# Issue order of the tensor and vector engines in the gated FFN prologue and first chunk, and of the vector engine in the fp8 FFN round

A Trainium2 kernel in raw Bass, reviewed for correctness before it was run.

## The reference

~~~python
import numpy as np
import jax
import jax.numpy as jnp
def _softmax(x, axis=-1):
    return jax.nn.softmax(x, axis=axis)
def _gelu(x):
    return jax.nn.gelu(x, approximate=True)
def _silu(x):
    return jax.nn.silu(x)
def _sigmoid(x):
    return jax.nn.sigmoid(x)
def _layernorm(x, axis=-1, eps=1e-05):
    m = jnp.mean(x, axis=axis, keepdims=True)
    v = jnp.var(x, axis=axis, keepdims=True)
    return (x - m) / jnp.sqrt(v + eps)
def _scatter_add(tgt, idx, src, axis=0):
    return tgt.at[idx].add(src)
def _segment_sum(src, seg, n):
    return jax.ops.segment_sum(src, seg, n)
kernel_name = 'mk_xattn_ffn_d2_seqx_r4_37b101'
def setup_inputs(seed: int=0):
    np.random.seed(seed)
    _w = jnp.asarray
    def _rec_inputs():
        import jax
        import jax.numpy as jnp
        _rk = jax.random.key(seed)
        x = 0.0001212 + 1 * jax.random.normal(jax.random.fold_in(_rk, 1), (8, 256, 1024), jnp.float32)
        _lenS = 256 - jax.random.randint(jax.random.fold_in(_rk, 7), (8,), 0, max(1, 256 // 4) + 1, jnp.int32)
        _lenS2 = 256 - jax.random.randint(jax.random.fold_in(_rk, 8), (8,), 0, max(1, 256 // 4) + 1, jnp.int32)
        _ctx_4096P = jax.random.normal(jax.random.fold_in(_rk, 11), (8, 16, 1024), jnp.float32)
        _ctx_4096c = jax.random.dirichlet(jax.random.fold_in(_rk, 511), 0.3 * jnp.ones((16,), jnp.float32), (8, 256))
        _ctx_4096t = jnp.einsum('bsk,bkd->bsd', _ctx_4096c, _ctx_4096P)
        _ctx_4096t = _ctx_4096t * jax.lax.rsqrt(jnp.mean(jnp.square(_ctx_4096t)) + 1e-12) * 0.953939
        ctx_4096 = -0.000125008 + 0.999885 * (_ctx_4096t + 0.3 * jax.random.normal(jax.random.fold_in(_rk, 611), (8, 256, 1024), jnp.float32))
        return (x, ctx_4096)
    x, ctx_4096 = _rec_inputs()
    def _L0_xattn_setup():
        import jax, jax.numpy as jnp
        import numpy as np
        N, C, S = (16, 128, 1024)
        rng = jax.random.key(seed)
        k1, k2, k3 = jax.random.split(rng, 3)
        return {'key': jax.random.normal(k1, (N, C, S), dtype=jnp.float32), 'value': jax.random.normal(k2, (N, C, S), dtype=jnp.float32), 'query': jax.random.normal(k3, (N, C, S), dtype=jnp.float32)}
    _L0_xattn_all = _L0_xattn_setup()
    _L0_xattn_in = {k: v for k, v in _L0_xattn_all.items() if k in ()}
    del _L0_xattn_all
    def _L0_ffn_setup():
        import jax, jax.numpy as jnp
        import numpy as np
        NF4 = jnp.array([-1.0, -0.6961928009986877, -0.5250730514526367, -0.39491748809814453, -0.28444138169288635, -0.18477343022823334, -0.09105003625154495, 0.0, 0.07958029955625534, 0.16093020141124725, 0.24611230194568634, 0.33791524171829224, 0.44070982933044434, 0.5626170039176941, 0.7229568362236023, 1.0], dtype=jnp.float32)
        BLOCK = 64
        def dequant_nf4(codes, scales):
            out_dim, in_dim = codes.shape
            vals = NF4[codes].reshape(out_dim, in_dim // BLOCK, BLOCK)
            return (vals * scales[:, :, None]).reshape(out_dim, in_dim)
        key = jax.random.key(seed)
        ks = jax.random.split(key, 7)
        H, I = (1024, 2752)
        B, S = (4, 512)
        return {'x': jax.random.normal(ks[0], (B, S, H), dtype=jnp.float32), 'gate_codes': jax.random.randint(ks[1], (I, H), 0, 16, dtype=jnp.int32), 'gate_scales': jax.random.uniform(ks[2], (I, H // BLOCK), dtype=jnp.float32) * 0.02, 'up_codes': jax.random.randint(ks[3], (I, H), 0, 16, dtype=jnp.int32), 'up_scales': jax.random.uniform(ks[4], (I, H // BLOCK), dtype=jnp.float32) * 0.02, 'down_codes': jax.random.randint(ks[5], (H, I), 0, 16, dtype=jnp.int32), 'down_scales': jax.random.uniform(ks[6], (H, I // BLOCK), dtype=jnp.float32) * 0.02}
    _L0_ffn_all = _L0_ffn_setup()
    _L0_ffn_in = {k: v for k, v in _L0_ffn_all.items() if k in ('gate_codes', 'gate_scales', 'up_codes', 'up_scales', 'down_codes', 'down_scales')}
    del _L0_ffn_all
    def _L1_xattn_setup():
        import jax, jax.numpy as jnp
        import numpy as np
        import math
        EPS = 1e-05
        LAMBDA = 0.6
        def _crucial_k(C):
            f = math.floor(LAMBDA * C)
            return f + f % 2
        def _conv1d(y, w):
            return jax.lax.conv_general_dilated(y, w, window_strides=(1,), padding=((3, 3),), dimension_numbers=('NCH', 'OIH', 'NCH'))
        def _norm_active(z, gamma, beta):
            mu = jnp.mean(z, axis=(0, 2), keepdims=True)
            var = jnp.mean((z - mu) ** 2, axis=(0, 2), keepdims=True)
            zn = (z - mu) * jax.lax.rsqrt(var + EPS)
            zn = zn * gamma.reshape(1, -1, 1) + beta.reshape(1, -1, 1)
            return jax.nn.sigmoid(jax.nn.relu(zn))
        key = jax.random.key(seed)
        k1, k2, k3 = jax.random.split(key, 3)
        B, C, L = (32, 64, 1024)
        x = jax.random.normal(k1, (B, C, L), dtype=jnp.float32)
        channel_map = jax.random.normal(k2, (B, C, L), dtype=jnp.float32)
        fan_in = 2 * 7
        bound = 1.0 / math.sqrt(fan_in)
        conv_w = jax.random.uniform(k3, (1, 2, 7), jnp.float32, -bound, bound)
        bn_gamma = jnp.ones((1,), jnp.float32)
        bn_beta = jnp.zeros((1,), jnp.float32)
        return {'x': x, 'channel_map': channel_map, 'conv_w': conv_w, 'bn_gamma': bn_gamma, 'bn_beta': bn_beta}
    _L1_xattn_all = _L1_xattn_setup()
    _L1_xattn_in = {k: v for k, v in _L1_xattn_all.items() if k in ('conv_w', 'bn_gamma', 'bn_beta')}
    del _L1_xattn_all
    def _L1_ffn_setup():
        import jax, jax.numpy as jnp
        import numpy as np
        FP8 = jnp.float8_e4m3fn
        def _quant_fp8(x, scale_inv):
            return (x * scale_inv).astype(FP8)
        key = jax.random.key(seed)
        k1, k2, k3 = jax.random.split(key, 3)
        B, S, IN, OUT = (4, 512, 1024, 1024)
        inp = jax.random.normal(k1, (B, S, IN), dtype=jnp.float32)
        weight = jax.random.normal(k2, (IN, OUT), dtype=jnp.float32) * 0.02
        bias = jax.random.normal(k3, (OUT,), dtype=jnp.float32)
        input_scale = jnp.ones((1,), dtype=jnp.float32)
        weight_scale = jnp.ones((1,), dtype=jnp.float32)
        return {'inp': inp, 'weight': weight, 'bias': bias, 'input_scale': input_scale, 'weight_scale': weight_scale}
    _L1_ffn_all = _L1_ffn_setup()
    _L1_ffn_in = {k: v for k, v in _L1_ffn_all.items() if k in ('weight', 'bias', 'input_scale', 'weight_scale')}
    del _L1_ffn_all
    return {'x': x, 'ctx_4096': ctx_4096, 'L0_ffn_gate_codes': _L0_ffn_in['gate_codes'], 'L0_ffn_gate_scales': _L0_ffn_in['gate_scales'], 'L0_ffn_up_codes': _L0_ffn_in['up_codes'], 'L0_ffn_up_scales': _L0_ffn_in['up_scales'], 'L0_ffn_down_codes': _L0_ffn_in['down_codes'], 'L0_ffn_down_scales': _L0_ffn_in['down_scales'], 'L1_xattn_conv_w': _L1_xattn_in['conv_w'], 'L1_xattn_bn_gamma': _L1_xattn_in['bn_gamma'], 'L1_xattn_bn_beta': _L1_xattn_in['bn_beta'], 'L1_ffn_weight': _L1_ffn_in['weight'], 'L1_ffn_bias': _L1_ffn_in['bias'], 'L1_ffn_input_scale': _L1_ffn_in['input_scale'], 'L1_ffn_weight_scale': _L1_ffn_in['weight_scale']}
def reference(x, ctx_4096, L0_ffn_gate_codes, L0_ffn_gate_scales, L0_ffn_up_codes, L0_ffn_up_scales, L0_ffn_down_codes, L0_ffn_down_scales, L1_xattn_conv_w, L1_xattn_bn_gamma, L1_xattn_bn_beta, L1_ffn_weight, L1_ffn_bias, L1_ffn_input_scale, L1_ffn_weight_scale):
    import jax
    import jax.numpy as jnp
    def _L0_xattn_ref(key, value, query):
        import jax, jax.numpy as jnp
        import numpy as np
        N, C, S = (16, 128, 1024)
        KC = key.shape[1]
        sim = jnp.einsum('ncs,nds->ncd', key, query) * KC ** (-0.5)
        sim = jax.nn.softmax(sim, axis=1)
        context = jnp.einsum('ncd,nds->ncs', sim, value)
        return context
    def _L0_ffn_ref(x, gate_codes, gate_scales, up_codes, up_scales, down_codes, down_scales):
        import jax, jax.numpy as jnp
        import numpy as np
        NF4 = jnp.array([-1.0, -0.6961928009986877, -0.5250730514526367, -0.39491748809814453, -0.28444138169288635, -0.18477343022823334, -0.09105003625154495, 0.0, 0.07958029955625534, 0.16093020141124725, 0.24611230194568634, 0.33791524171829224, 0.44070982933044434, 0.5626170039176941, 0.7229568362236023, 1.0], dtype=jnp.float32)
        BLOCK = 64
        def dequant_nf4(codes, scales):
            out_dim, in_dim = codes.shape
            vals = NF4[codes].reshape(out_dim, in_dim // BLOCK, BLOCK)
            return (vals * scales[:, :, None]).reshape(out_dim, in_dim)
        Wg = dequant_nf4(gate_codes, gate_scales)
        Wu = dequant_nf4(up_codes, up_scales)
        Wd = dequant_nf4(down_codes, down_scales)
        gate = jnp.einsum('bsh,ih->bsi', x, Wg)
        up = jnp.einsum('bsh,ih->bsi', x, Wu)
        inter = jax.nn.silu(gate) * up
        return jnp.einsum('bsi,hi->bsh', inter, Wd)
    def _L1_xattn_ref(x, channel_map, conv_w, bn_gamma, bn_beta):
        import jax, jax.numpy as jnp
        import numpy as np
        import math
        EPS = 1e-05
        LAMBDA = 0.6
        def _crucial_k(C):
            f = math.floor(LAMBDA * C)
            return f + f % 2
        def _conv1d(y, w):
            return jax.lax.conv_general_dilated(y, w, window_strides=(1,), padding=((3, 3),), dimension_numbers=('NCH', 'OIH', 'NCH'))
        def _norm_active(z, gamma, beta):
            mu = jnp.mean(z, axis=(0, 2), keepdims=True)
            var = jnp.mean((z - mu) ** 2, axis=(0, 2), keepdims=True)
            zn = (z - mu) * jax.lax.rsqrt(var + EPS)
            zn = zn * gamma.reshape(1, -1, 1) + beta.reshape(1, -1, 1)
            return jax.nn.sigmoid(jax.nn.relu(zn))
        B, C, L = x.shape
        k = _crucial_k(C)
        cm = jnp.moveaxis(channel_map, 1, 2)
        _, topk_idx = jax.lax.top_k(cm, k)
        b_idx = jnp.arange(B)[:, None, None]
        l_idx = jnp.arange(L)[None, :, None]
        mask = jnp.zeros((B, L, C), x.dtype).at[b_idx, l_idx, topk_idx].set(1.0)
        crucial_channels = jnp.moveaxis(mask, 2, 1)
        subcrucial_channels = 1.0 - crucial_channels
        crucial_features = crucial_channels * x
        subcrucial_features = subcrucial_channels * x
        c_max = jnp.max(crucial_features, axis=1, keepdims=True)
        c_avg = jnp.mean(crucial_features, axis=1, keepdims=True) * (C / k)
        s_max = jnp.max(subcrucial_features, axis=1, keepdims=True)
        s_avg = jnp.mean(subcrucial_features, axis=1, keepdims=True) * (C / (C - k))
        crucial_x = jnp.concatenate([c_max, c_avg], axis=1)
        subcrucial_x = jnp.concatenate([s_max, s_avg], axis=1)
        A_S1 = _norm_active(_conv1d(crucial_x, conv_w), bn_gamma, bn_beta)
        A_S2 = _norm_active(_conv1d(subcrucial_x, conv_w), bn_gamma, bn_beta)
        return crucial_features * A_S1 + subcrucial_features * A_S2
    def _L1_ffn_ref(inp, weight, bias, input_scale, weight_scale):
        import jax, jax.numpy as jnp
        import numpy as np
        FP8 = jnp.float8_e4m3fn
        def _quant_fp8(x, scale_inv):
            return (x * scale_inv).astype(FP8)
        in_features = weight.shape[0]
        lead = inp.shape[:-1]
        x = inp.reshape(-1, in_features)
        x_q = _quant_fp8(x, 1.0 / input_scale)
        w_q = _quant_fp8(weight, 1.0 / weight_scale)
        acc = jnp.einsum('ni,io->no', x_q.astype(jnp.float32), w_q.astype(jnp.float32))
        out = acc * (input_scale * weight_scale) + bias
        return out.reshape(*lead, out.shape[-1])
    x = x + _L0_xattn_ref(ctx_4096, ctx_4096, _layernorm(x, axis=-1))
    x = x + _L0_ffn_ref(_layernorm(x, axis=-1), L0_ffn_gate_codes, L0_ffn_gate_scales, L0_ffn_up_codes, L0_ffn_up_scales, L0_ffn_down_codes, L0_ffn_down_scales)
    x = x + _L1_xattn_ref(_layernorm(x, axis=-1), ctx_4096, L1_xattn_conv_w, L1_xattn_bn_gamma, L1_xattn_bn_beta)
    x = x + _L1_ffn_ref(_layernorm(x, axis=-1), L1_ffn_weight, L1_ffn_bias, L1_ffn_input_scale, L1_ffn_weight_scale)
    return x
_drawn_inputs = setup_inputs
def setup_inputs(seed=0):
    import zlib
    import numpy as np
    out = dict(_drawn_inputs(seed))
    spreads = {}
    factors = {'L0_ffn_gate_scales': 8.0, 'L0_ffn_up_scales': 8.0, 'L0_ffn_down_scales': 8.0}
    for name, (base, spread) in spreads.items():
        noise = np.random.default_rng([zlib.crc32(name.encode()), seed]).standard_normal(out[name].shape)
        drawn = base * np.exp(spread * noise) if base else spread * noise
        out[name] = jnp.asarray(drawn.astype(out[name].dtype))
    for name, factor in factors.items():
        out[name] = (out[name] * factor).astype(out[name].dtype)
    return out
~~~

## The kernel before

This version passed the check below.

Parts that the change does not touch are left out, as marked.

~~~python
import math
from contextlib import ExitStack
import numpy as np
import concourse.bass as bass
import concourse.mybir as mybir
F32 = mybir.dt.float32
BF16 = mybir.dt.bfloat16
I32 = mybir.dt.int32
ALU = mybir.AluOpType
ACT = mybir.ActivationFunctionType
AX = mybir.AxisListType
P = 128
B, C, D = 8, 256, 1024
CT = C // P
NT = B * CT
KT = D // P
I = 2752
NB = -(-I // P)
LAST = I - (NB - 1) * P
SB = 64
HW = 512
EPS = 1e-5
TOPK = math.floor(0.6 * C) + math.floor(0.6 * C) % 2
REST = C - TOPK
ROUNDS = -(-REST // 8)
GONE = -3.0e38
EXPONENT = 0x7F800000
TO_GRID = 1.5 * 2.0 ** 20
FP8_LEAST = 2.0 ** -6
OVERFLOW = 7.4e35
LOW = [(-0.09372339397668839, 0.6533904075622559), (-0.11047609895467758, 0.7263457775115967),
       (-0.060643620789051056, 0.14096669852733612), (-0.2653747797012329, 0.132687509059906)]
HIGH = [(0.08134989440441132, -0.5712188482284546), (0.0918029323220253, -0.6719170212745667),
        (0.0301042553037405, -0.350259393453598), (0.15513597428798676, -2.1334710121154785)]
class Steps:
    def __init__(self, eng, sem, base=0):
        self.eng, self.sem, self.base, self.n = eng, sem, base, 0
    def done(self, ins):
        ins.then_inc(self.sem, 1)
        self.n += 1
    def wait(self, held=None):
        self.eng.wait_ge(self.sem, self.base + self.n)
        if held is not None:
            self.eng.sem_inc(held, 1)
def at(m, n):
    return isinstance(m, int) and m == n
def identity(nc, pool, made, sem, n):
# ... lines 48 to 51 left out
CHUNK = 2
CHUNKS = NB // CHUNK
UNITS = 6 * CHUNK
PACKED = 2 * LAST <= P
EARLY = 5
GROUPS = NT * P // HW
PASSES = ((0, 0), (0, 1), (1, 0))
TILES = B * KT
TILE_CHUNK = 6
LANE_ROUNDS = TILE_CHUNK // 2 * ROUNDS
AHEAD = ROUNDS // 2
GROUP_ROUNDS = 4
def unit(c, j):
    if j >= UNITS:
        c, j = c + 1, j - UNITS
# ... lines 67 to 76 left out
    return which, n, half, LAST if at(n, NB - 1) else P, buf
def number(c, j):
    return EARLY + UNITS * c + j
def code_slot(j):
# ... lines 81 to 94 left out
def attention(nc, x, ctx, weight, w_scale, codes_in, scales_in, ctx_t, w8_t, X, xT, codes, ident, identb):
    with ExitStack() as st:
        def sb(name, shape, dt=F32):
            return st.enter_context(nc.sbuf_tensor(name, shape, dt))
        def sem(name):
            return st.enter_context(nc.semaphore(name))
# ... lines 101 to 119 left out
        turned = [st.enter_context(nc.psum_tensor(f"a_turn{i}", [P, HW], F32)) for i in range(4)]
        scores = st.enter_context(nc.psum_tensor("a_scores", [P, CT, C], F32))
        cont = [st.enter_context(nc.psum_tensor(f"a_cont{i}", [P, HW], F32)) for i in range(2)]
# ... lines 123 to 170 left out
        def _(sp):
# ... lines 172 to 203 left out
            for which in range(2):
                sp.dma_start(gu_scale[which][:, 0:NB - 1, :],
                             scales_in[which][0:(NB - 1) * P, :].rearrange("(n p) s -> p n s", p=P)).then_inc(scale_in, 16)
                sp.dma_start(gu_scale[which][0:LAST, NB - 1, :], scales_in[which][(NB - 1) * P:I, :]).then_inc(scale_in, 16)
            sp.dma_start(dn_scale[:], scales_in[2].rearrange("(t p) s -> p t s", p=P)).then_inc(scale_in, 16)
            sp.wait_ge(kt_out, 16 * B)
# ... lines 210 to 321 left out
        def _(dve):
            def variances(n, k, var):
# ... lines 324 to 331 left out
                steps.wait()
                nc.vector.tensor_scalar(ve[:, k, :], mv[:, k, :, 1], EPS, None, ALU.add).then_inc(var, 1)
            def normed(dst, n, k, made):
                for a in range(CT):
# ... lines 336 to 343 left out
            def body(m, p, first, second):
# ... lines 345 to 379 left out
                if first:
                    dve.wait_ge(scored, m + 1)
                    steps.done(nc.vector.tensor_reduce(low[:], scores[:], AX.X, ALU.min))
                    steps.wait()
                    nc.vector.tensor_scalar(bias[:], low[:], 1.0 / math.sqrt(C), None, ALU.mult).then_inc(bias_made, 1)
                if second:
                    for f in range(4):
# ... lines 387 to 389 left out
                        nc.vector.tensor_tensor(xT[1][:, 4 * kk:4 * kk + 4, cols],
                                                turned[f][:].rearrange("p (k t) -> p k t", k=4),
                                                xT[0][:, 4 * kk:4 * kk + 4, cols], ALU.subtract).then_inc(lo_made, 1)
                if first:
                    dve.wait_ge(exped, 2 * m + 2)
# ... lines 395 to 410 left out
def gated_ffn(nc, codes_in, ctx_t, mask_t, X, xT, codes, x2_mv, identb):
    with ExitStack() as st:
        def sb(name, shape, dt=F32):
            return st.enter_context(nc.sbuf_tensor(name, shape, dt))
        def ps(name, shape, dt=F32):
            return st.enter_context(nc.psum_tensor(name, shape, dt))
        def sem(name):
            return st.enter_context(nc.semaphore(name))
# ... lines 419 to 459 left out
        def size(un):
            which, _, _, r, _ = un
            return (r, HW) if which < 2 else (P, HW * r // P)
        def chunks(eng, chunk):
            with eng.Fori(0, CHUNKS - 2) as c:
                chunk(c)
# ... lines 466 to 468 left out
        def _(sp):
# ... lines 470 to 473 left out
            for t in range(3):
                load(t, t)
            def chunk(c):
                for k in range(TILE_CHUNK):
                    t = TILE_CHUNK * c + k
# ... lines 479 to 488 left out
        def _(pool):
# ... lines 490 to 497 left out
            def pair(c, j, i):
                a, n = size(unit(c, j))
                side = (low_line, high_line)[i]
                pool.wait_ge(lined, 4 * number(c, j) + i + 1)
                nc.gpsimd.tensor_tensor(side[2][0:a, 0:n], side[2][0:a, 0:n], side[3][0:a, 0:n], ALU.add).then_inc(paired, 1)
            def difference(c, j):
# ... lines 504 to 524 left out
            for j in range(UNITS - EARLY, UNITS):
                step(-1, j)
            def chunk(c):
                for s in range(UNITS):
                    step(c, s)
                    if s < CHUNK * GROUPS:
                        b, tg = s // GROUPS, s % GROUPS
                        r = LAST if at(CHUNK * c + b, NB - 1) else P
                        cols = slice(tg * HW, (tg + 1) * HW)
                        pool.wait_ge(inner_high, CHUNK * GROUPS * c + s + 1)
                        nc.gpsimd.tensor_tensor(inner[b][1][0:r, cols], act_in[tg % 2][0:r, :], inner[b][0][0:r, cols],
                                                ALU.subtract).then_inc(inner_low, 1)
            chunks(pool, chunk)
        @block.scalar
        def _(act):
            act.sem_inc(placed, 2)
            def lines(c, j, first):
                un = unit(c, j)
                if un is None:
                    return
                a, n = size(un)
                u = number(c, j)
                slot = code_slot(j)
                if first == 2:
                    act.wait_ge(code_in[slot], 16 * (4 * c + (j + EARLY) // 3 + 1))
                for side in range(2):
                    if first == 2 and not at(u, 0):
                        act.wait_ge((paired, decoded)[side], (3, 1)[side] * u)
                    for i in (first, first + 1):
# ... lines 554 to 556 left out
            def high(c, j):
                a, n = size(unit(c, j))
                u = number(c, j)
                act.wait_ge(scaled, u + 1)
                act.wait_ge(turned, u + 1)
                nc.scalar.activation(parts[j % 2][0:a, 0, 0:n], weight[j % 2][0:a, 0:n], ACT.Copy).then_inc(high_made, 1)
            def place(c, j):
                which, n, half, r, buf = unit(c, j)
                u = number(c, j)
                act.wait_ge(turned, u + 3)
                if which < 2:
                    w, lo = (0, which * r) if r < P and PACKED else (which, 0)
                    dst = gu_w[buf][:, w, :, 4 * half:4 * half + 4, lo:lo + r]
                    src = turn_ps[j % 2][:, :, 0:4 * r].rearrange("p h (k i) -> p h k i", k=4)
                else:
                    dst = dn_w[buf][0:r, :, half * HW:(half + 1) * HW]
                    src = turn_ps[j % 2][0:r, :, :]
                nc.scalar.activation(dst, src, ACT.Copy).then_inc(placed, 1)
            def step(c, j):
                lines(c, j + 1, 2)
                if unit(c, j) is not None:
                    high(c, j)
                lines(c, j + 1, 0)
            act.wait_ge(bias_made, 1)
            for first in (2, 0):
                lines(-1, UNITS - EARLY, first)
            for j in range(UNITS - EARLY, UNITS):
                step(-1, j)
                place(-1, j)
            def chunk(c):
                for s in range(UNITS):
                    step(c, s)
                    if s < CHUNK * GROUPS:
                        b, tg = s // GROUPS, s % GROUPS
                        r = LAST if at(CHUNK * c + b, NB - 1) else P
                        g = CHUNK * GROUPS * c + s
                        act.wait_ge(gu_made, g + 1)
                        act.wait_ge(inner_low, g + 1)
                        nc.scalar.activation(act_in[tg % 2][0:r, :], gate_ps[tg % 2][0:r, :], ACT.Silu).then_inc(silu_made, 1)
                        act.wait_ge(gated, g + 3)
                        nc.scalar.activation(inner[b][0][0:r, tg * HW:(tg + 1) * HW], act_in[tg % 2][0:r, :],
                                             ACT.Copy).then_inc(inner_high, 1)
                    if unit(c, s) is not None:
                        place(c, s)
            chunks(act, chunk)
        @block.tensor
        def _(pe):
            pe.sem_inc(turned, 2)
            def turn(c, j):
                which, n, half, r, buf = unit(c, j)
                u = number(c, j)
                pe.wait_ge(low_made, u + 3)
                pe.wait_ge(placed, u + 1)
                for h in range(2):
                    for k in range(4):
                        if which < 2:
                            ins = nc.tensor.transpose(turn_ps[j % 2][:, h, k * r:(k + 1) * r],
                                                      parts[j % 2][0:r, h, k * P:(k + 1) * P], identb[0:r, 0:r])
                        else:
                            ins = nc.tensor.transpose(turn_ps[j % 2][0:r, h, k * P:(k + 1) * P],
                                                      parts[j % 2][:, h, k * r:(k + 1) * r], identb[:])
                ins.then_inc(turned, 1)
            def product(c, b, tg, which):
                r = LAST if at(CHUNK * c + b, NB - 1) else P
                rows = 2 * r if r < P and PACKED else r
                out = (gate_ps, up_ps)[which][tg % 2][0:rows, :]
                for k in range(KT):
                    for n, (wp, xp) in enumerate(PASSES):
                        ins = nc.tensor.matmul(out, gu_w[b][:, which, wp, k, 0:rows], xT[xp][:, k, tg * HW:(tg + 1) * HW],
                                               start=(k == 0 and n == 0), stop=(k == KT - 1 and n == 2))
                return ins
            first = UNITS - EARLY
            turn(-1, first)
            turn(-1, first + 1)
            pe.wait_ge(placed, number(-1, first + 1) + 3)
            for tg in range(2):
                product(0, 0, tg, 0)
                turn(-1, first + 2 + tg)
            pe.wait_ge(placed, number(-1, first + 3) + 3)
            product(0, 0, 0, 1).then_inc(gu_made, 1)
            turn(-1, first + 4)
            product(0, 0, 1, 1).then_inc(gu_made, 1)
            turn(0, 0)
            def chunk(c, done=0):
                for b in range(CHUNK):
                    r = LAST if at(CHUNK * c + b, NB - 1) else P
                    pe.wait_ge(placed, number(c, b * GROUPS - 1) + 2)
                    for tg in range(done if b == 0 else 0, GROUPS):
                        g = 2 * GROUPS * c + GROUPS * b + tg
                        pe.wait_ge(gated, g + 1)
                        if b == 0 and tg == 1:
                            pe.wait_ge(added, 2 * NT * c + 4)
                        for which in range(1 if r < P and PACKED else 2):
                            ins = product(c, b, tg, which)
                        ins.then_inc(gu_made, 1)
                        s = GROUPS * b + tg
                        for j in range(s - 1 if done else s, s if done and s < CHUNK * GROUPS - 1 else s + 1):
                            if unit(c, j) is not None:
                                turn(c, j)
                pe.wait_ge(placed, number(c, 7) + 2)
                for t in range(NT):
                    if t % 4 == 0:
                        pe.wait_ge(inner_low, 2 * GROUPS * c + GROUPS + t // 4 + 3)
                    for h in range(2):
                        o = 2 * t + h
                        if o == 2:
                            pe.wait_ge(gated, 2 * GROUPS * (c + 1) + 2)
                        pe.wait_ge(added, 2 * NT * c + o + 1)
                        for b in range(CHUNK):
                            r = LAST if at(CHUNK * c + b, NB - 1) else P
                            for n, (wp, xp) in enumerate(PASSES):
                                ins = nc.tensor.matmul(down_ps[o % 4][:], inner[b][xp][0:r, t * P:(t + 1) * P],
                                                       dn_w[b][0:r, wp, h * HW:(h + 1) * HW],
                                                       start=(b == 0 and n == 0), stop=(b == CHUNK - 1 and n == 2))
                        ins.then_inc(down_made, 1)
                    s = CHUNK * GROUPS + t // 4
                    if t % 4 == 3 and unit(c, s) is not None:
                        turn(c, s)
            chunk(0, done=2)
            with pe.Fori(1, CHUNKS - 2) as c:
                chunk(c)
            chunk(CHUNKS - 2)
            chunk(CHUNKS - 1)
        @block.vector
        def _(dve):
            def join(c, j, part):
                un = unit(c, j)
                if un is None:
                    return
                which, n, half, r, _ = un
                a, m = size(un)
                u = number(c, j)
                lo, hi = ([x[0:a, 0:m] for x in side] for side in (low_line, high_line))
                w = weight[j % 2][0:a, 0:m]
                if part == 0:
                    dve.wait_ge(lined, 4 * u + 3)
                    dve.wait_ge(low_made, u + 1)
                    nc.vector.tensor_tensor(w, lo[0], lo[1], ALU.max)
                    dve.wait_ge(lined, 4 * u + 4)
                    nc.vector.tensor_tensor(hi[0], hi[0], hi[1], ALU.max).then_inc(joined, 1)
                elif part == 1:
                    dve.wait_ge(joined, 2 * u + 1)
                    nc.vector.tensor_tensor(w, hi[0], w, ALU.subtract).then_inc(joined, 1)
                elif part == 2:
                    dve.wait_ge(joined, 2 * u + 2)
                    dve.wait_ge(paired, 3 * u + 3)
                    nc.vector.tensor_tensor(w, w, hi[2], ALU.add).then_inc(decoded, 1)
                else:
                    if which < 2:
                        scale = gu_scale[which][0:r, bass.ds(n, 1), 8 * half:8 * half + 8].rearrange("p o s -> p (o s)")
                        scale = scale.unsqueeze(2).to_broadcast([r, HW // SB, SB])
                        w = w.rearrange("p (s i) -> p s i", i=SB)
# ... lines 709 to 713 left out
                    nc.vector.tensor_tensor(w, w, scale, ALU.mult).then_inc(scaled, 1)
            steps, last = None, [0, 0]
            def turn_of(c, lane, n):
                if lane == 0:
                    k, n = 2 * (n // ROUNDS) + 1, n % ROUNDS
                else:
                    n += AHEAD
                    k, n = 2 * (n // ROUNDS), n % ROUNDS
                t = TILE_CHUNK * c + k
                return None if isinstance(t, int) and t >= TILES else (k, n)
            def find(c, n, lanes=(0, 1)):
                for lane in lanes:
                    turn = turn_of(c, lane, n)
                    if turn is None:
                        continue
                    k, m = turn
                    if m == 0:
                        dve.wait_ge(left_in[k % 3], 16 * (2 * c + k // 3 + 1))
                        dve.sem_inc(held, 1)
                    elif last[lane]:
                        dve.wait_ge(found, last[lane])
                    steps.done(nc.vector.max(best[lane][:], left[k % 3][:, ::-1]))
                    last[lane] = steps.n
            def mark(c, n, lanes=(0, 1)):
                for lane in lanes:
                    turn = turn_of(c, lane, n)
                    if turn is None:
                        continue
                    k, m = turn
                    dve.wait_ge(found, last[lane])
                    if m == ROUNDS - 1 and REST % 8:
                        steps.done(nc.vector.memset(best[lane][:, REST % 8:8], GONE))
                        steps.wait()
                    row = left[k % 3][:, ::-1]
                    steps.done(nc.vector.match_replace(row, best[lane][:], row, GONE))
                    last[lane] = steps.n
                    if m == ROUNDS - 1:
                        steps.wait()
                        dve.wait_ge(mask_out, 16 * (TILE_CHUNK * c + k + 1))
                        nc.vector.tensor_scalar(mask[:], left[k % 3][:], GONE, None, ALU.is_gt).then_inc(mask_made, 1)
            def statistics(t):
                steps.wait()
                if t < NT:
                    dve.wait_ge(added, 2 * NT * (CHUNKS - 1) + 2 * t + 6)
                    for h in range(2):
                        ins = nc.vector.bn_stats(stats[:, t % 2, h, :], X[:, t, h * HW:(h + 1) * HW])
                    steps.done(ins)
                if t > 0:
                    steps.done(nc.vector.bn_aggr(x2_mv[:, t - 1, :], stats[:, (t - 1) % 2, :, :]))
            def clear():
                steps.wait()
                dve.sem_clear(found)
                last[:] = 0, 0
            dve.sem_inc(gated, 2)
            dve.sem_inc(added, 4)
            for side, table in enumerate((LOW, HIGH)):
                for i, (_, bias) in enumerate(table):
                    ins = nc.vector.memset(line_bias[:, side, i:i + 1], bias)
            ins.then_inc(bias_made, 1)
            dve.wait_ge(scale_in, 16 * 5)
            steps = Steps(dve, found)
            n = -AHEAD
            for j in range(UNITS - EARLY, UNITS):
                for part in range(4):
                    join(-1, j, part)
                for n in range(n, min(n + 2, 0)):
                    find(0, n, (1,))
                    mark(0, n, (1,))
                n += 1
            clear()
            def chunk(c):
                nonlocal steps
                steps = Steps(dve, found)
                n = 0
                for s in range(CHUNK * GROUPS):
                    join(c, s, 0)
                    find(c, n)
                    join(c, s, 1)
                    mark(c, n)
                    join(c, s, 2)
                    find(c, n + 1)
                    join(c, s, 3)
                    mark(c, n + 1)
                    for m in range(n + 2, n + GROUP_ROUNDS):
                        find(c, m)
                        mark(c, m)
                    n += GROUP_ROUNDS
                    b, tg = s // GROUPS, s % GROUPS
                    r = LAST if at(CHUNK * c + b, NB - 1) else P
                    g = CHUNK * GROUPS * c + s
                    dve.wait_ge(silu_made, g + 1)
                    up = gate_ps[tg % 2][r:2 * r, :] if r < P and PACKED else up_ps[tg % 2][0:r, :]
                    nc.vector.tensor_tensor(act_in[tg % 2][0:r, :], act_in[tg % 2][0:r, :], up, ALU.mult).then_inc(gated, 1)
                for o in range(2 * NT):
                    s, m = CHUNK * GROUPS + o // 8, o % 8
                    t, h = o // 2, o % 2
                    piece = X[:, t, h * HW:(h + 1) * HW]
# ... lines 811 to 814 left out
                    elif n < LANE_ROUNDS:
                        if m % 2 == 0:
                            find(c, n)
                        else:
                            mark(c, n)
                            n += 1
                    if at(c, CHUNKS - 1) and h == 1 and t > 0:
                        statistics(t - 1)
                if at(c, CHUNKS - 1):
                    statistics(NT - 1)
                    statistics(NT)
                clear()
            chunks(dve, chunk)
def rows_variances(nc, dve, steps, held, X, n, stats, mv, ve, var):
    for a in range(CT):
        for h in range(2):
            ins = nc.vector.bn_stats(stats[:, a, h, :], X[:, bass.ds(CT * n + a, 1), h * HW:(h + 1) * HW])
    steps.done(ins)
    steps.wait(held)
    for a in range(CT):
        ins = nc.vector.bn_aggr(mv[:, a, :], stats[:, a, :, :])
    steps.done(ins)
    steps.wait()
    nc.vector.tensor_scalar(ve[:], mv[:, :, 1], EPS, None, ALU.add).then_inc(var, 1)
def there(b):
    return not isinstance(b, int) or 0 <= b < B
def reused(b):
    return not isinstance(b, int) or b >= 2
def pooled(nc, mask_t, conv, gamma, beta, w8_t, X, x2_mv, gates, norms, w8, mask, xn, ident):
    with ExitStack() as st:
        def sb(name, shape, dt=F32):
            return st.enter_context(nc.sbuf_tensor(name, shape, dt))
        def sem(name):
            return st.enter_context(nc.semaphore(name))
# ... lines 849 to 869 left out
        turn_ps = [st.enter_context(nc.psum_tensor(f"c_turn{i}", [P, 2, C], F32)) for i in range(4)]
        z_ps = st.enter_context(nc.psum_tensor("c_z_ps", [P, 2, TILES], F32))
        sum_ps = st.enter_context(nc.psum_tensor("c_sum_ps", [P, 2, 2], F32))
# ... lines 873 to 946 left out
        def _(act):
# ... lines 948 to 957 left out
            def place(b, p):
                if reused(b):
                    act.wait_ge(out_made, b - 1)
                for f in range(4):
                    act.wait_ge(turned, 4 * b + f + 1)
                    nc.scalar.activation(xlT[p][:, 2 * f:2 * f + 2, :], turn_ps[f][:], ACT.Copy).then_inc(placed, 1)
            def sum_out(b, p):
                act.wait_ge(out_made, b + 1)
# ... lines 966 to 987 left out
        def _(pe):
            def body(b, p):
                pe.wait_ge(normed, b + 1)
                for f in range(4):
                    if not at(b, 0):
                        pe.wait_ge(placed, 4 * b + f - 3)
                    for j in range(4):
                        k, a = 2 * f + j // 2, j % 2
# ... lines 996 to 1009 left out
            for i in range(2):
                pe.wait_ge(summed, i + 1)
                nc.tensor.matmul(sum_ps[:, i, :], ones[:], zsum[:], start=True, stop=True).then_inc(totalled, 1)
        @block.vector
        def _(dve):
            steps = Steps(dve, step)
            nc.vector.tensor_scalar(ve[:], x2_mv[:, :, 1], EPS, None, ALU.add).then_inc(var, 1)
            def taps_of(c):
                for t in range(7):
                    if t == 0:
                        steps.done(nc.vector.tensor_scalar(band[:, c, :], joint[:, t:t + 3 * P], taps[:, c, t:t + 1], None, ALU.mult))
                    else:
                        steps.wait()
                        steps.done(nc.vector.scalar_tensor_tensor(band[:, c, :], joint[:, t:t + 3 * P], taps[:, c, t:t + 1], band[:, c, :],
                                                                  ALU.mult, ALU.add))
            def rates(b, p):
                if reused(b):
                    dve.wait_ge(normed, b - 1)
# ... lines 1028 to 1041 left out
            def body(b, p):
                dve.wait_ge(placed, 4 * b + 4)
                dve.wait_ge(mask_in[p], 8 * (b - p) + 16)
                if reused(b):
# ... lines 1046 to 1087 left out
def gates_and_fp8_ffn(nc, mask_t, bias, in_scale, w_scale, out, X, gates, norms, w8, mask, xn, ident, identb):
    with ExitStack() as st:
        def sb(name, shape, dt=F32):
            return st.enter_context(nc.sbuf_tensor(name, shape, dt))
        def ps(name, shape, dt=F32):
            return st.enter_context(nc.psum_tensor(name, shape, dt))
        def sem(name):
            return st.enter_context(nc.semaphore(name))
# ... lines 1096 to 1178 left out
        def _(pool):
# ... lines 1180 to 1184 left out
            def add_gated(b, p):
                pool.wait_ge(gate_used, 4 * b + 4)
                rows = X[:, bass.ds(CT * b, CT), :]
                nc.gpsimd.tensor_tensor(rows, rows, xn[p][:], ALU.add).then_inc(x3_made, 1)
            add_gated(0, 0)
            root_of(0)
            add_gated(1, 1)
            pool.wait_ge(small_in, 48)
            def body(b, p):
# ... lines 1194 to 1199 left out
                rows = X[:, bass.ds(CT * b, CT), :]
                nc.gpsimd.tensor_tensor(rows, rows, bias_row[:].to_broadcast([P, CT, D]), ALU.add).then_inc(biased, 1)
            rounds(pool, body)
        @block.scalar
        def _(act):
# ... lines 1205 to 1236 left out
            def body(b, p):
# ... lines 1238 to 1243 left out
                for a in range(CT):
                    act.wait_ge(turned, 2 * b + a + 3)
                    nc.scalar.activation(x8T[p][:, a, :, :], turn_ps[a][:], ACT.Copy).then_inc(placed, 1)
                if reused(b):
                    act.wait_ge(backed, b)
# ... lines 1249 to 1257 left out
        def _(pe):
            def turn_gate(b, p, f):
# ... lines 1260 to 1266 left out
                ins.then_inc(gate_turned, 1)
            def turn(b, p):
                pe.wait_ge(rounded, b + 1)
                for a in range(CT):
                    if not at(b, 0):
                        pe.wait_ge(placed, 2 * b + a - 1)
                    for k in range(KT):
                        ins = nc.tensor.transpose(turn_ps[a][:, k, :], x8[p][:, a, k * P:(k + 1) * P], identb[:])
                    ins.then_inc(turned, 1)
            def multiply(b, p, o):
                a, h = o // 2, o % 2
                if h == 0:
                    pe.wait_ge(placed, 2 * b + a + 1)
                pe.wait_ge(finished, 4 * b + (4, 2, 3, 5)[o])
                for k in range(KT):
# ... lines 1282 to 1291 left out
            def body(b, p):
# ... lines 1293 to 1297 left out
                if there(b + 3):
                    for f in range(3):
                        turn_gate(b + 3, 1 - p, f)
                turn(b, p)
            rounds(pe, body)
            for o in range(4):
                multiply(B - 1, 1, o)
        @block.vector
        def _(dve):
# ... lines 1307 to 1312 left out
            def use_gate(b, p, f):
# ... lines 1314 to 1317 left out
                dve.wait_ge(gate_turned, 4 * b + f + 1)
                nc.vector.tensor_tensor(piece, piece, gate_ps[f % 3][:], ALU.mult).then_inc(gate_used, 1)
            def variances(b):
                dve.wait_ge(x3_made, b + 1)
                rows_variances(nc, dve, steps, held, X, b, stats, mv, ve, var)
            def rates(b, p):
                dve.wait_ge(root, b + 1)
                if reused(b):
                    dve.wait_ge(scaled, 2 * b - 2)
                steps.done(nc.vector.tensor_scalar(rate[p][:], rstd[:], scales[:, 2:3], None, ALU.mult))
                steps.wait()
                nc.vector.scalar_tensor_tensor(offset[p][:], mv[:, :, 0], -1.0, rate[p][:], ALU.mult, ALU.mult).then_inc(rated, 1)
            def finish(b, p, o):
                a, h = o // 2, o % 2
                if o == 0:
                    dve.wait_ge(flagged, 2 * b + 4)
                    nc.vector.tensor_scalar(back[p][:], flag[p][:], scales[:, 3:4], None, ALU.add).then_inc(backed, 1)
                    dve.wait_ge(backed, b + 2)
                    dve.wait_ge(biased, b + 1)
# ... lines 1337 to 1350 left out
            variances(0)
            dve.wait_ge(small_in, 48)
            nc.vector.tensor_tensor(scales[:, 3:4], scales[:, 0:1], scales[:, 1:2], ALU.mult)
            steps.done(nc.vector.reciprocal(scales[:, 2:3], scales[:, 0:1]))
            steps.wait()
            rates(0, 0)
            before = steps.n
            def body(b, p):
                nonlocal steps
                steps = Steps(dve, step, before + 4 * b)
                if there(b + 3):
                    take(b + 3, 1 - p)
                dve.wait_ge(scaled, 2 * b + 2)
                steps.done(nc.vector.tensor_scalar(grid[p][:].bitcast(I32), y[p][:].bitcast(I32), EXPONENT, None, ALU.bitwise_and))
                steps.wait()
                nc.vector.tensor_scalar(grid[p][:], grid[p][:], FP8_LEAST, TO_GRID, ALU.max, ALU.mult).then_inc(gridded, 1)
                if there(b + 2):
                    for f in range(3):
                        use_gate(b + 2, p, f)
                if there(b + 1):
                    variances(b + 1)
                if there(b + 2):
                    use_gate(b + 2, p, 3)
                for o in range(4):
                    if not at(b, 0):
                        finish(b - 1, 1 - p, o)
                    if o == 1:
                        dve.wait_ge(lifted, b + 1)
                        if reused(b):
                            dve.wait_ge(turned, 2 * b)
                            dve.wait_ge(flagged, 2 * b)
                        nc.vector.tensor_tensor(x8[p][:], y[p][:], grid[p][:], ALU.subtract).then_inc(rounded, 1)
                        if there(b + 1):
                            rates(b + 1, 1 - p)
            rounds(dve, body)
            for o in range(4):
                finish(B - 1, 1, o)
def program(nc, x, ctx, gate_codes, gate_scales, up_codes, up_scales, down_codes, down_scales, conv_w, gamma, beta,
            weight, bias, in_scale, w_scale, out):
    ctx_t = nc.dram_tensor("ctx_t", [B, KT, P, C], F32, kind="Internal").ap()
    w8_t = nc.dram_tensor("w8_t", [KT, P, D], BF16, kind="Internal").ap()
    mask_t = nc.dram_tensor("mask_t", [TILES, P, C], BF16, kind="Internal").ap()
    with ExitStack() as st:
        X = st.enter_context(nc.sbuf_tensor("x_rows", [P, NT, D], F32))
        ident = st.enter_context(nc.sbuf_tensor("ident", [P, P], F32))
        identb = st.enter_context(nc.sbuf_tensor("identb", [P, P], BF16))
        x2_mv = st.enter_context(nc.sbuf_tensor("x2_mv", [P, NT, 2], F32))
        with ExitStack() as ffn:
            xT = [ffn.enter_context(nc.sbuf_tensor(f"xT_{n}", [P, KT, NT * P], BF16)) for n in ("high", "low")]
            code = [ffn.enter_context(nc.sbuf_tensor(f"code{i}", [P, HW], BF16)) for i in range(3)]
            code_in = [ffn.enter_context(nc.semaphore(f"code_in{i}")) for i in range(3)]
            gu_scale = [ffn.enter_context(nc.sbuf_tensor(f"gate_up_scale{i}", [P, NB, D // SB], F32)) for i in range(2)]
            dn_scale = ffn.enter_context(nc.sbuf_tensor("down_scale", [P, KT, I // SB], F32))
            codes = code, code_in, gu_scale, dn_scale, ffn.enter_context(nc.semaphore("scale_in"))
            codes_in, scales_in = (gate_codes, up_codes, down_codes), (gate_scales, up_scales, down_scales)
            attention(nc, x, ctx, weight, w_scale, codes_in, scales_in, ctx_t, w8_t, X, xT, codes, ident, identb)
            gated_ffn(nc, codes_in, ctx_t, mask_t, X, xT, codes, x2_mv, identb)
        w8 = st.enter_context(nc.sbuf_tensor("w8", [P, KT, D], BF16))
        gates = st.enter_context(nc.sbuf_tensor("gates", [P, 2, TILES], F32))
        mask = [st.enter_context(nc.sbuf_tensor(f"mask{p}", [P, KT, C], BF16)) for p in range(2)]
        xn = [st.enter_context(nc.sbuf_tensor(f"xn{p}", [P, CT, D], F32)) for p in range(2)]
        norms = st.enter_context(nc.sbuf_tensor("norms", [P, 2, NT], F32))
        pooled(nc, mask_t, conv_w, gamma, beta, w8_t, X, x2_mv, gates, norms, w8, mask, xn, ident)
        gates_and_fp8_ffn(nc, mask_t, bias, in_scale, w_scale, out, X, gates, norms, w8, mask, xn, ident, identb)
_INS = ["x", "ctx_4096", "L0_ffn_gate_codes", "L0_ffn_gate_scales", "L0_ffn_up_codes", "L0_ffn_up_scales",
        "L0_ffn_down_codes", "L0_ffn_down_scales", "L1_xattn_conv_w", "L1_xattn_bn_gamma", "L1_xattn_bn_beta",
        "L1_ffn_weight", "L1_ffn_bias", "L1_ffn_input_scale", "L1_ffn_weight_scale"]
_OUTS = [((B, C, D), "float32")]
def kernel(**inputs):
    import numpy as _np
    import concourse.bacc as _bacc
    from concourse import mybir as _mybir
    from concourse.bass_utils import run_bass_kernel_spmd as _run
    nc = _bacc.Bacc("TRN2", target_bir_lowering=False, num_devices=1)
    arrays, args = {}, []
    for name in _INS:
        a = _np.ascontiguousarray(inputs[name])
        arrays[f"in_{name}_dram"] = a
        args.append(nc.dram_tensor(f"in_{name}_dram", a.shape, _mybir.dt.from_np(a.dtype), kind="ExternalInput").ap())
    for i, (shape, dtype) in enumerate(_OUTS):
        dt = _mybir.dt.from_np(_np.dtype(dtype))
        args.append(nc.dram_tensor(f"out_{i}_dram", shape, dt, kind="ExternalOutput").ap())
    program(nc, *args)
    r = _run(nc, [arrays], core_ids=[0])
    got = tuple(r.results[0][f"out_{i}_dram"] for i in range(len(_OUTS)))
    return got[0]
~~~

## The change

The tensor engine's special treatment of the first FFN chunk goes away. It now transposes the five early weight units and then runs every chunk, the first included, through one body driven by `chunks(pe, chunk)`, as the other engines do. The vector engine decodes the five early units back to back and only then runs the six head-start rounds of the top-k search. In the fp8 FFN, the next batch's `rates` are issued ahead of the current batch's rounding subtract, so that the scalar engine can scale the next rows sooner.

~~~diff
--- before.py
+++ after.py
@@ -615,45 +615,30 @@
                         else:
                             ins = nc.tensor.transpose(turn_ps[j % 2][0:r, h, k * P:(k + 1) * P],
                                                       parts[j % 2][:, h, k * r:(k + 1) * r], identb[:])
                 ins.then_inc(turned, 1)
-            def product(c, b, tg, which):
-                r = LAST if at(CHUNK * c + b, NB - 1) else P
-                rows = 2 * r if r < P and PACKED else r
-                out = (gate_ps, up_ps)[which][tg % 2][0:rows, :]
-                for k in range(KT):
-                    for n, (wp, xp) in enumerate(PASSES):
-                        ins = nc.tensor.matmul(out, gu_w[b][:, which, wp, k, 0:rows], xT[xp][:, k, tg * HW:(tg + 1) * HW],
-                                               start=(k == 0 and n == 0), stop=(k == KT - 1 and n == 2))
-                return ins
-            first = UNITS - EARLY
-            turn(-1, first)
-            turn(-1, first + 1)
-            pe.wait_ge(placed, number(-1, first + 1) + 3)
-            for tg in range(2):
-                product(0, 0, tg, 0)
-                turn(-1, first + 2 + tg)
-            pe.wait_ge(placed, number(-1, first + 3) + 3)
-            product(0, 0, 0, 1).then_inc(gu_made, 1)
-            turn(-1, first + 4)
-            product(0, 0, 1, 1).then_inc(gu_made, 1)
-            turn(0, 0)
-            def chunk(c, done=0):
+            for j in range(UNITS - EARLY, UNITS):
+                turn(-1, j)
+            def chunk(c):
                 for b in range(CHUNK):
                     r = LAST if at(CHUNK * c + b, NB - 1) else P
                     pe.wait_ge(placed, number(c, b * GROUPS - 1) + 2)
-                    for tg in range(done if b == 0 else 0, GROUPS):
+                    for tg in range(GROUPS):
                         g = 2 * GROUPS * c + GROUPS * b + tg
                         pe.wait_ge(gated, g + 1)
                         if b == 0 and tg == 1:
                             pe.wait_ge(added, 2 * NT * c + 4)
-                        for which in range(1 if r < P and PACKED else 2):
-                            ins = product(c, b, tg, which)
+                        packed = r < P and PACKED
+                        rows = 2 * r if packed else r
+                        for which in range(1 if packed else 2):
+                            out = (gate_ps, up_ps)[which][tg % 2][0:rows, :]
+                            for k in range(KT):
+                                for n, (wp, xp) in enumerate(PASSES):
+                                    ins = nc.tensor.matmul(out, gu_w[b][:, which, wp, k, 0:rows], xT[xp][:, k, tg * HW:(tg + 1) * HW],
+                                                           start=(k == 0 and n == 0), stop=(k == KT - 1 and n == 2))
                         ins.then_inc(gu_made, 1)
-                        s = GROUPS * b + tg
-                        for j in range(s - 1 if done else s, s if done and s < CHUNK * GROUPS - 1 else s + 1):
-                            if unit(c, j) is not None:
-                                turn(c, j)
+                        if unit(c, GROUPS * b + tg) is not None:
+                            turn(c, GROUPS * b + tg)
                 pe.wait_ge(placed, number(c, 7) + 2)
                 for t in range(NT):
                     if t % 4 == 0:
                         pe.wait_ge(inner_low, 2 * GROUPS * c + GROUPS + t // 4 + 3)
@@ -671,13 +656,9 @@
                         ins.then_inc(down_made, 1)
                     s = CHUNK * GROUPS + t // 4
                     if t % 4 == 3 and unit(c, s) is not None:
                         turn(c, s)
-            chunk(0, done=2)
-            with pe.Fori(1, CHUNKS - 2) as c:
-                chunk(c)
-            chunk(CHUNKS - 2)
-            chunk(CHUNKS - 1)
+            chunks(pe, chunk)
         @block.vector
         def _(dve):
             def join(c, j, part):
                 un = unit(c, j)
@@ -771,16 +752,14 @@
                     ins = nc.vector.memset(line_bias[:, side, i:i + 1], bias)
             ins.then_inc(bias_made, 1)
             dve.wait_ge(scale_in, 16 * 5)
             steps = Steps(dve, found)
-            n = -AHEAD
             for j in range(UNITS - EARLY, UNITS):
                 for part in range(4):
                     join(-1, j, part)
-                for n in range(n, min(n + 2, 0)):
-                    find(0, n, (1,))
-                    mark(0, n, (1,))
-                n += 1
+            for n in range(-AHEAD, 0):
+                find(0, n, (1,))
+                mark(0, n, (1,))
             clear()
             def chunk(c):
                 nonlocal steps
                 steps = Steps(dve, found)
@@ -1374,15 +1353,15 @@
                 for o in range(4):
                     if not at(b, 0):
                         finish(b - 1, 1 - p, o)
                     if o == 1:
+                        if there(b + 1):
+                            rates(b + 1, 1 - p)
                         dve.wait_ge(lifted, b + 1)
                         if reused(b):
                             dve.wait_ge(turned, 2 * b)
                             dve.wait_ge(flagged, 2 * b)
                         nc.vector.tensor_tensor(x8[p][:], y[p][:], grid[p][:], ALU.subtract).then_inc(rounded, 1)
-                        if there(b + 1):
-                            rates(b + 1, 1 - p)
             rounds(dve, body)
             for o in range(4):
                 finish(B - 1, 1, o)
 def program(nc, x, ctx, gate_codes, gate_scales, up_codes, up_scales, down_codes, down_scales, conv_w, gamma, beta,
~~~

## The check

The check is the build for the chip, then a run in the instruction-level simulator with its race detector on. The run must end, and the outputs must be finite and agree with the reference within bounds. The ways it can end:

A. it passes
B. a data race: two accesses to the same memory (SBUF, PSUM or DRAM) that nothing orders, a PSUM bank conflict among them
C. a semaphore race: a wait that different increments can meet, or an increment or clear that is not ordered with a wait and can change what the wait sees
D. deadlock or hang: instructions wait on each other for ever, whether the build finds the cycle, the simulator stops, or the run times out
E. NaN or inf turns up in an output or on the way
F. wrong values: finite, but they differ from the reference by more than the check allows
G. a read of memory that was never written or still holds another tile's data, or an access out of bounds
H. the build refuses the kernel: no space, an operand or instruction that the hardware rules do not allow, or a check of the builder such as low-precision accumulation
I. the chip stops the program with an error

## The review, before the run

Constants: NB = 22, LAST = 64, CHUNKS = 11, GROUPS = 4, UNITS = 12, EARLY = 5, ROUNDS = 13, AHEAD = 6.

**PE prologue against ACT.** `turn(-1, 7..11)` are units u = 0..4.
- Each waits `placed >= u + 1`. With `act.sem_inc(placed, 2)` this needs place(u-2).
- ACT's `place` waits `turned >= u + 3`, which is turn u after the 2 preset. ACT's `high` waits `turned >= u + 1`, which is turn u-2. No cycle arises.
- `turn_ps[j % 2]` alternates 1,0,1,0,1 and then 0 at j = 0 of chunk 0, so each half is reused only after its place.

**Weights for the first products.** `placed >= number(c, -1) + 2` is 12c + 6, so units 0..12c+3 are placed. For c = 0 these are both halves of gate and up for block 0. The removed code confirms this order: it waited for two units before gate and four before up. At b = 1 the wait is 12c + 10 (8 units). Before the down products it is 12c + 14 (12 units).

**Presets in chunk 0.** Groups 0 and 1 now wait `gated >= 1` and `>= 2`, met by `dve.sem_inc(gated, 2)`. At tg = 1 the wait is `added >= 4`, met by `dve.sem_inc(added, 4)`. Only DVE raises `gated`, and the preset comes first.

**Turns inside chunk 0.** turn(0, s) now follows group s, as it already did for c >= 1.
- turn(0,0), u = 5: needs low_made 8, fed by ACT's high(0,0) before ACT waits for gu_made. It also needs placed 6, already met.
- turn(0,1), u = 6: needs high(0,1), which follows place(0,0), which needs only turn(0,0).
- ACT at s = 0 needs gu_made 1, and PE raises it before turn(0,0).
- `gu_made` still rises 8 per chunk, matching `g + 1`.

**Weight buffer reuse.** Turns s = 0..2 feed block 1, s = 3..6 feed the down weights, and s = 7 starts block 0 of the next chunk, after all block 0 products. Matmuls finish in issue order, so `turned` also covers the earlier reads.

**PSUM.** The waits on `gated` and on `added` at tg = 1 and at o = 2 remain. The start and stop flags and the packed last block (64 + 64 rows) are unchanged. The Trainium skill's "PSUM — Partial Sum Buffer" forbids different engines in one bank and quadrant at once; these waits provide that separation in the new first chunk.

**Loop bounds.** `chunks` runs `Fori(0, 9)`, and ACT, Pool and DVE already use the same helper. The removed local `first` has no remaining use on PE.

**DVE prologue.** `range(-6, 0)` gives six find/mark pairs on lane 1, the same six as before, spread then over three units. Twelve increments of `found` precede `clear()`, which waits before `sem_clear`. placeholder The `left` tile is loaded by SP independently, so delaying its use blocks nothing the joins need.

**rates before the subtract (least trusted).** DVE now waits `root >= b + 2` before raising `rounded`.
- Root comes from Pool after `var`, which `variances(b + 1)` raises earlier in this same body.
- Pool's other inputs shown here, gridded and the last use_gate of b + 2, are also issued earlier. A cycle would need a Pool wait, ahead of that root, on `rounded` or on work that follows it, in the elided body lines; nothing shown suggests one.
- `rate[1-p]` and `offset[1-p]`: `scaled >= 2b` covers the old readers, and this body has already waited for 2b + 2.
- An earlier `rated` lets ACT write `y[1-p]` sooner. Its last vector reader, subtract(b-1), is ordered by finish(b-1, 0), whose product depends on turn(b-1) and so on `rounded`. The current subtract reads `y[p]`, the other buffer.
- Steps: one for grid, two for variances, one for rates, in unchanged order, so `before + 4 * b` holds.

**Numerics.** The same operations run on the same operands; only issue order changes. No tile, shape or dtype changes.

A 93%, B 2%, C 1.5%, D 2%, E 0.3%, F 0.5%, G 0.3%, H 0.3%, I 0.1%.

Forecast: A.

## The result

The version passed the check.

## Why

The run decides the letter: it ended, without a race and with matching values. What follows is why, from the printed code.

**First chunk on PE.** `chunk` no longer has a special case, so the starting counts must carry groups 0 and 1.
- `pe.wait_ge(gated, g + 1)` asks for 1 and 2, and `dve.sem_inc(gated, 2)` gives 2.
- At tg = 1 `pe.wait_ge(added, 2 * NT * c + 4)` asks for 4, and `dve.sem_inc(added, 4)` gives exactly that.
- A preset of `added` below 4 would hang PE. Adds come after down products, which PE has yet to issue.

**Weights read by the first products.** `pe.wait_ge(placed, number(c, b * GROUPS - 1) + 2)` asks for 6 at c = 0, b = 0. Two are preset, so units 0 to 3 are placed. The old prologue waited for two placed units before its gate products and for four before its up products, so four covers both. A wait two lower would not by itself have ordered the up products after unit 3, the last part of up in `gu_w[0]`, nor does the `placed` wait of turn(-1, 11), u = 4, which asks only for 5 and covers units 0 to 2.

**Order of groups and turns.** PE raises `gu_made` for group s and then runs `turn(c, GROUPS * b + tg)`.
- turn(0,1) is u = 6 and asks `low_made` for 9, which depends on ACT's `high(0,1)`.
- ACT reaches that only after `act.wait_ge(gu_made, g + 1)` and `act.wait_ge(gated, g + 3)` at s = 0.
- PE raises `gu_made` to 1 before turn(0,0) and turn(0,1), so ACT and DVE can go on.
- Had turn(0,1) been put in front of group 0, PE would have waited on `low_made` while ACT waited on `gu_made`, for ever.

**DVE head start.** Both versions run lane 1 for n = -6 to -1. Each n gives one `find` and one `mark`, so `found` reaches 12, and `clear()` waits for it before `dve.sem_clear(found)`. The next `chunk` builds a fresh `Steps` with base 0. Moving the six rounds below `clear()` would have left 12 in `found`, and the early waits of chunk 0 would have passed too soon.

**rates before the subtract.**
- `rates(b + 1, 1 - p)` waits for `root >= b + 2`. `variances(b + 1)`, which raises `var`, stands earlier in the same body.
- Had `rates` gone above `variances(b + 1)`, the root would have depended on a `var` that DVE had not yet issued.
- Its wait `scaled >= 2b` is below the `scaled >= 2b + 2` that the body has already passed.
- The subtract reads `y[p]` and `grid[p]`, while `rates` writes `rate[1 - p]` and `offset[1 - p]`.
- Steps per full body stay at one for grid, two for variances and one for rates, which matches `before + 4 * b`.

**Not settled by reading.** The elided Pool and ACT lines of the fp8 part hold the waits on `rated`, `gridded` and the root inputs, and the PSUM bank layout of the gated FFN and the starting counts of `low_made` and `inner_low` are elided too. For those the pass stands in for a proof. No run with one of these orders altered is shown, so the slips above are not run. Whether the change is faster or slower is not shown either.

## On a chip

Not run on a chip. The Trainium skill's "PSUM — Partial Sum Buffer" says that engines meeting in one bank and quadrant raise an error and can corrupt data. The waits on `gated`, `added` and `placed` hold PE's writes back by count rather than by speed, as far as the code shows, but no chip timing is shown.

## The review in hindsight

The forecast was right. The deciding step was to count the preset semaphores against the first chunk's waits: `gated` 1 and 2 against a preset of 2, `added` 4 against 4, `placed` 6 against two preset plus four units. The second was to see that `variances(b + 1)` still precedes `rates(b + 1, 1 - p)`. The review named the moved `rates` as the place of least trust, said what a cycle would need, and marked that it lay in elided lines.

One step was thinner than it reads. It says that `high(0,1)` "follows place(0,0), which needs only turn(0,0)". On ACT, `place(c, s)` at s = 0 also stands behind `act.wait_ge(inner_low, g + 1)` and `act.wait_ge(gated, g + 3)`. The first asks for 1, and the starting count of `inner_low` is elided. The second asks for 3, so it needs DVE's first multiply. That multiply needs `silu_made` 1, which ACT raises just before, and DVE's joins for unit (0,0), whose lines ACT issued in the prologue. As far as the printed lines show, the chain closes without a cycle, so the conclusion stands, but it should have been followed through DVE.

## What to carry to other kernels

When a special first trip is folded into the general loop body, put the first trip's index into every wait and check it against the preset counts, one semaphore at a time. When work is moved later or earlier on one engine, find what other engines wait for from it, and follow each chain through every in-order engine until it ends at something already issued. Where a semaphore is cleared, count its increments before the clear in both versions.
